# A change to a kernel

A Trainium2 kernel in raw Bass. Each change is traced through the code before it is run; then its result is given, and at the end why.

## The inputs

From the reference program:

~~~python
kernel_name = 'mk_recurrent_d1_jaxref_r8_36ad3b'
~~~

The reference program's inputs, by name, type and shape:

~~~text
L0_attn_X: float32 [2, 1024, 256]
L0_attn_S_n: float32 [2, 256]
L0_attn_W_Q: float32 [256, 256]
L0_attn_hh_b: float32 [256]
L0_attn_gn_weight: float32 [256]
L0_attn_gn_bias: float32 [256]
L0_ffn_Wr: float32 [32, 256]
L0_ffn_br: float32 [32]
L0_ffn_W1: float32 [32, 128, 256]
L0_ffn_W2: float32 [32, 256, 128]
L0_ffn_Ws1: float32 [256, 256]
L0_ffn_Ws2: float32 [256, 256]
~~~

## The kernel

This version passes the check below. Parts that the changes do not touch are left out, as marked.

~~~python
import numpy as np
import concourse.bass as bass
from concourse import mybir
from contextlib import ExitStack
from functools import partial
ALU = mybir.AluOpType
ACT = mybir.ActivationFunctionType
AX = mybir.AxisListType
F32 = mybir.dt.float32
F16 = mybir.dt.float16
I32 = mybir.dt.int32
P = 128
B, T, D = 2, 1024, 256
KC = D // P
E, M = 32, 128
SH = 256
NS = SH // M
N = NS + E
G, EG = 8, E // 8
KG, K = 4, 6
CH = 512
NCH = B * T // CH
J = CH // P
NT = B * T // P
NG, GW = 32, 8
PAIR = 2
ROPE = 64
WCOLS = D + D
RING = 4
HRING = 8
BODY = 8
LAG = 4
AHEAD = 4
MAGIC = 0x5f3759df
W_SCALE = 64.0
WQ_SCALE = 256.0
WR_SCALE = 64.0
SCALE = 2.5
MARK = 4.0
NONE = -1.0
def build(nc, x, wts, wr, br, wq, hh_b, gn_w, gn_b, cos, sin, ident, out, gates):
    with ExitStack() as ctx:
        def sb(name, shape, dt=F32):
            return ctx.enter_context(nc.sbuf_tensor(name, shape, dt))
        def sem(name):
            return ctx.enter_context(nc.semaphore(name))
        xs = sb("xs", [P, NT, D])
        xh = sb("xh", [P, 2, KC, B * T], F16)
# ... lines 49 to 69 left out
        id16 = sb("id16", [P, P], F16)
        power = sb("power", [P, J])
# ... lines 72 to 76 left out
        xn = sb("xn", [P, J, D])
        xn16 = sb("xn16", [P, 2, J, D], F16)
        stats = sb("stats", [P, J, 6])
        mv = sb("mv", [P, J, 2])
        vare = sb("vare", [P, J])
        rstd = sb("rstd", [P, J])
        nmean = sb("nmean", [P, J])
        shift = sb("shift", [P, J])
# ... lines 85 to 98 left out
        gate_t = sb("gate_t", [P, P])
# ... lines 100 to 112 left out
        ysl = sb("ysl", [P, 2, KC, CH])
        hp = ctx.enter_context(nc.psum_tensor("hp", [P, RING, CH], F32))
        acc = ctx.enter_context(nc.psum_tensor("acc", [P, KC, CH], F32))
        bank_a = ctx.enter_context(nc.psum_tensor("bank_a", [P, CH], F32))
        bank_b = ctx.enter_context(nc.psum_tensor("bank_b", [P, CH], F32))
        x_landed = [sem(f"x_landed{c}") for c in range(NCH)]
        router_landed = sem("router_landed")
        branch_landed = sem("branch_landed")
        consts_ready = sem("consts_ready")
        w_landed = [sem(f"w_landed{s}") for s in range(RING)]
        gate_landed = [sem(f"gate_landed{s}") for s in range(RING)]
        gate_stored = sem("gate_stored")
        out_stored = sem("out_stored")
        var_ready = sem("var_ready")
        rstd_ready = sem("rstd_ready")
        xn_hi_ready = sem("xn_hi_ready")
        xn_full_ready = sem("xn_full_ready")
        xn_ready = sem("xn_ready")
        xt_ready = sem("xt_ready")
        xh_ready = sem("xh_ready")
        logits_ready = sem("logits_ready")
        th_ready = sem("th_ready")
        gate_ready = sem("gate_ready")
# ... lines 136 to 162 left out
        ITERS = E // BODY
        BATCHES = NT - J + 1
        assert ITERS == J and BODY % RING == 0
        block = ctx.enter_context(nc.Block())
        def slot(k):
            return k % RING
        def looped(c):
            return 1, ITERS if c == 1 else ITERS - 1
        def routes(c):
            return c < NCH - 1
        def normalises(c, i):
            return c < NCH - 2 or (c == NCH - 2 and not (isinstance(i, int) and i == ITERS - 1))
        def branches(c):
            return 0 < c < NCH - 1
        def pair(c, i):
            return i + (c - 1) * ITERS
# ... lines 179 to 181 left out
        def splits(c, i, s):
            return c == 0 and not (isinstance(i, int) and i == ITERS - 1 and AHEAD + NS + i * BODY + s >= N)
        def iterate(engine, c, body):
            first, last = looped(c)
            body(c, 0)
            with engine.Fori(first, last) as i:
                body(c, i)
            for i in range(last, ITERS):
                body(c, i)
        def settle(engine, _):
            engine.drain()
        @block.sync
        def _(sp):
            def load_x(c):
                sp.dma_start(xs[:, c * J:(c + 1) * J, :], x[c].rearrange("j p d -> p j d"))\
                  .then_inc(x_landed[c], 16)
            def load_w(e, s):
                sp.dma_start(wst[:, s, :], wts[:, bass.ds(e * WCOLS, WCOLS)]).then_inc(w_landed[s], 16)
            load_x(0)
            for dst, src in ((id_sb[:, :], ident), (wr_sb[:, :, :], wr), (br_sb[:, :], br)):
                sp.dma_start(dst, src).then_inc(router_landed, 16)
            load_w(0, 0)
            load_w(1, 1)
            load_x(1)
            for e in range(2, RING):
                load_w(e, e)
            for e in range(RING, AHEAD + NS):
                sp.wait_ge(wlo_ready, e - RING + 1)
                load_w(e, slot(e))
            for dst, src in ((wq_sb[:, :, :], wq), (hb_sb[:, :], hh_b.partition_broadcast(P)),
                             (gw_sb[:, :], gn_w.partition_broadcast(P)), (gb_sb[:, :], gn_b.partition_broadcast(P)),
                             (cos_sb[:, :, :], cos), (sin_sb[:, :, :], sin)):
                sp.dma_start(dst, src).then_inc(branch_landed, 16)
            for c in range(2, NCH):
                load_x(c)
            def load_gate(c, e, s):
                sp.dma_start(gate_bc[:, s, :], gates[c, bass.ds(e, 1), :].broadcast_to([P, CH]))\
                  .then_inc(gate_landed[s], 16)
            def iteration(c, i):
                for s in range(BODY):
                    if not (isinstance(i, int) and i == 0 and s < RING):
                        sp.wait_ge(h_done, i * BODY + (c * N + NS + s - RING + 1))
                    elif c > 0:
                        sp.wait_ge(h_done, c * N + s - RING + 1)
                    load_gate(c, i * BODY + s, slot(s))
                    if splits(c, i, s):
                        e = AHEAD + NS + s
                        sp.wait_ge(wlo_ready, i * BODY + (e - RING + 1))
                        load_w(i * BODY + e, slot(e))
            for c in range(NCH):
                sp.wait_ge(gate_stored, 16 * J * (c + 1))
                iterate(sp, c, iteration)
        @block.gpsimd
        def _(pool):
            settled = partial(settle, pool)
            settled(nc.gpsimd.memset(power[:, :], -0.5))
            def row_rstd(n, nj):
                pool.wait_ge(var_ready, n + 1)
                settled(nc.gpsimd.tensor_tensor(rstd[:, 0:nj], vare[:, 0:nj], power[:, 0:nj], ALU.pow))
                nc.gpsimd.tensor_tensor(shift[:, 0:nj], nmean[:, 0:nj], rstd[:, 0:nj], ALU.mult)\
                  .then_inc(rstd_ready, 1)
            def low_x(n):
                pool.wait_ge(xn_hi_ready, n - 1)
                nc.gpsimd.tensor_tensor(xn16[:, 1, 0, :], xn[:, 0, :], xn16[:, 0, 0, :], ALU.subtract)\
                  .then_inc(xn_ready, 1)
            def newton():
                settled(nc.gpsimd.tensor_tensor(gnewt[:, :], grstd[:, :], grstd[:, :], ALU.mult))
                settled(nc.gpsimd.tensor_tensor(gnewt[:, :], gnewt[:, :], gvare[:, :], ALU.mult))
                settled(nc.gpsimd.tensor_scalar(gnewt[:, :], gnewt[:, :], -0.5, 1.5, ALU.mult, ALU.add))
                settled(nc.gpsimd.tensor_tensor(grstd[:, :], grstd[:, :], gnewt[:, :], ALU.mult))
            rows = lambda a: a[:, :].unsqueeze(1).broadcast_to([P, PAIR, D])
            def low(i, k):
                pool.wait_ge(hi_done, i * BODY + (k + 1))
                nc.gpsimd.tensor_tensor(hlo[:, k % HRING, :], hid[:, slot(k), :], hhi[:, k % HRING, :],
                                        ALU.subtract).then_inc(lo_done, 1)
            def iteration(c, i):
                q = pair(c, i)
                for s in range(BODY):
                    low(i, c * N + NS + s)
                    if scales(c, i):
                        if s == 0:
                            pool.wait_ge(seed_ready, q)
                            newton()
                        if s in (1, 2):
                            newton()
                        if s == 3:
                            by_group = hd[:, :, :].rearrange("p j (g w) -> p (j g) w", w=GW)
                            nc.gpsimd.tensor_tensor(hnorm[:, :, :].rearrange("p j (g w) -> p (j g) w", w=GW), by_group,
                                                    grstd[:, :].unsqueeze(2).broadcast_to([P, PAIR * NG, GW]),
                                                    ALU.mult).then_inc(hnorm_ready, 1)
                            settled(None)
                        if s == 5:
                            settled(nc.gpsimd.tensor_tensor(hnorm[:, :, :], hnorm[:, :, :], rows(gw_sb), ALU.mult))
                        if s == 6:
                            nc.gpsimd.tensor_tensor(hn[:, bass.ds((q - 1) * PAIR, PAIR), :], hnorm[:, :, :],
                                                    rows(gb_sb), ALU.add).then_inc(hn_ready, 1)
                    if s == 0 and normalises(c, i):
                        row_rstd(i + (c * J + 2), 1)
                    if s == 1 and normalises(c, i):
                        low_x(i + (c * J + 2))
            row_rstd(0, J)
            row_rstd(1, 1)
            for c in range(NCH):
                if c == 1:
                    pool.wait_ge(branch_landed, branch_consts)
                for u in range(NS):
                    low(0, c * N + u)
                iterate(pool, c, iteration)
        @block.scalar
        def _(act):
            def copy_x(n, t, nj):
                act.wait_ge(xt_ready, n + 1)
                for j in range(nj):
                    src = hp[:, j, :] if nj > 1 else bank_b[:, :]
                    last = nc.scalar.activation(
                        xh[:, :, :, bass.ds((t + j) * P, P)].rearrange("p h k t -> p (h k) t"),
                        src.bitcast(F16)[:, 0:2 * KC * P].rearrange("p (a t) -> p a t", t=P), ACT.Copy)
                last.then_inc(xh_ready, 1)
            def tanh_z(n, nj):
                act.wait_ge(logits_ready, n + 1)
                nc.scalar.activation(th[:, 0:nj, :].rearrange("p j e -> p (j e)"), bank_b[:, 0:nj * E], ACT.Tanh,
                                     scale=0.5 / WR_SCALE).then_inc(th_ready, 1)
            def store_gates(n, c, j, nj):
                act.wait_ge(gt_ready, n + 1)
                if nj == 1:
                    act.wait_ge(gate_stored, (n + (J - 1)) * 16)
                nc.scalar.activation(gate_t[0:nj * E, :], bank_a[0:nj * E, 0:P], ACT.Copy).then_inc(gts_ready, 1)
                act.wait_ge(gts_ready, n + 1)
                for q in range(nj):
                    act.dma_start(gates[c, :, bass.ds((j + q) * P, P)], gate_t[q * E:(q + 1) * E, :])\
                       .then_inc(gate_stored, 16)
            def normalise(n, t):
                act.wait_ge(rstd_ready, n + 1)
                act.wait_ge(xt_ready, n)
                nc.scalar.activation(xn[:, 0, :], xs[:, bass.ds(t, 1), :].squeeze(1), ACT.Identity,
                                     scale=rstd[:, 0:1], bias=shift[:, 0:1]).then_inc(xn_full_ready, 1)
                act.wait_ge(xn_full_ready, n - 1)
                nc.scalar.activation(xn16[:, 0, 0, :], xn[:, 0, :], ACT.Copy).then_inc(xn_hi_ready, 1)
            def split_w(e, s, landed):
                act.wait_ge(w_landed[s], landed)
                nc.scalar.activation(whi[:, bass.ds(e * WCOLS, WCOLS)], wst[:, s, :], ACT.Copy, scale=W_SCALE)\
                  .then_inc(whi_ready, 1)
            def half(i, k):
                act.wait_ge(h_done, i * BODY + (k + 1))
                nc.scalar.activation(hhi[:, k % HRING, :], hid[:, slot(k), :], ACT.Copy).then_inc(hi_done, 1)
            def step(c, i, u):
                k = c * N + u
                act.wait_ge(l1_done, i * BODY + (k + 1))
                if k >= RING or not (isinstance(i, int) and i == 0):
                    act.wait_ge(lo_done, i * BODY + (k - RING + 1))
                nc.scalar.activation(hid[:, slot(k), :], hp[:, slot(k), :], ACT.Relu).then_inc(relu_done, 1)
                act.wait_ge(relu_done, i * BODY + (k + 1))
                nc.scalar.activation(hid[:, slot(k), :], hid[:, slot(k), :], ACT.Square).then_inc(square_done, 1)
                if k > 0:
                    half(i, k - 1)
            def finish(c):
                for kc in range(KC):
                    act.wait_ge(acc_done, KC * c + kc + 1)
                    nc.scalar.activation(yth[:, kc, :], acc[:, kc, :], ACT.Tanh, scale=0.5 / W_SCALE)\
                      .then_inc(yth_ready, 1)
            def store(c):
                for h in range(2):
                    act.wait_ge(rows_ready, 2 * c + h + 1)
                    act.dma_start(out[c, 2 * h:2 * h + 2].rearrange("j p d -> p j d"),
                                  xs[:, c * J + 2 * h:c * J + 2 * h + 2, :]).then_inc(out_stored, 16)
            def iteration(c, i):
                q = pair(c, i)
                for s in range(BODY):
# ... lines 350 to 356 left out
                    if s == 4 and branches(c):
                        act.wait_ge(hpre_ready, q + 1)
                        nc.scalar.activation(hh[:, :, :], hpre[:, :, :], ACT.Tanh, scale=1.0 / WQ_SCALE)\
                          .then_inc(hh_ready, 1)
                    if s == 7 and routes(c):
                        store_gates(i + (c * J + 1), c + 1, i, 1)
                    if s == 6 and branches(c):
                        act.wait_ge(hd_ready, q + 1)
                        nc.scalar.activation(hh[:, :, :], hd[:, :, :], ACT.Square).then_inc(hsq_ready, 1)
                    if s == 7 and normalises(c, i):
                        copy_x(i + (c * J + 2), i + ((c + 1) * J + 1), 1)
                    for chunk, iter_, at in ((0, 0, 4), (1, 0, 7), (2, ITERS - 1, 4)):
                        if c == NCH - 1 and isinstance(i, int) and (i, s) == (iter_, at):
                            store(chunk)
                    if splits(c, i, s):
                        e = AHEAD + NS + s
                        split_w(i * BODY + e, slot(e), i * (16 * BODY // RING) + 16 * (e // RING + 1))
            act.wait_ge(router_landed, router_consts)
            nc.scalar.activation(id16[:, :], id_sb[:, :], ACT.Copy)
            nc.scalar.activation(brhi[:, :], br_sb[:, :], ACT.Copy, scale=WR_SCALE)
            nc.scalar.activation(wrhi[:, :, :], wr_sb[:, :, :], ACT.Copy, scale=WR_SCALE).then_inc(consts_ready, 1)
            for e in range(AHEAD):
                split_w(e, e, 16)
            copy_x(0, 0, J)
            tanh_z(0, J)
            for c in range(NCH):
                for u in range(NS):
                    step(c, 0, u)
                    if c == 0 and u == 0:
                        store_gates(0, 0, 0, J)
                        copy_x(1, J, 1)
                    if c == 0:
                        split_w(AHEAD + u, slot(AHEAD + u), 16 * ((AHEAD + u) // RING + 1))
                if c == 1:
                    act.wait_ge(branch_landed, branch_consts)
                    nc.scalar.activation(wqhi[:, :, :], wq_sb[:, :, :], ACT.Copy, scale=WQ_SCALE)\
                      .then_inc(wqhi_ready, 1)
                iterate(act, c, iteration)
            half(0, NCH * N - 1)
            finish(NCH - 1)
            store(NCH - 1)
            act.wait_ge(out_stored, 16 * 2 * NCH)
        @block.tensor
        def _(pe):
            def transpose_x(n, nj):
                pe.wait_ge(xn_ready, n + 1)
                if nj == 1:
                    pe.wait_ge(th_ready, n)
                for j in range(nj):
                    dst = (hp[:, j, :] if nj > 1 else bank_b[:, :]).bitcast(F16)
                    for half in range(2):
                        for kc in range(KC):
                            at = (half * KC + kc) * P
                            mm = nc.tensor.transpose(dst[:, at:at + P], xn16[:, half, j, kc * P:(kc + 1) * P],
                                                     id16[:, :])
                mm.then_inc(xt_ready, 1)
            def router(n, t, nj):
                pe.wait_ge(xh_ready, n + 1)
                for j in range(nj):
                    o = bank_b[:, j * E:(j + 1) * E]
                    cols = bass.ds((t + j) * P, P)
                    nc.tensor.matmul(o, ones[:, :], brhi[:, :], start=True, stop=False)
                    nc.tensor.matmul(o, ones[:, :], brlo[:, :], start=False, stop=False)
                    for kc in range(KC):
                        nc.tensor.matmul(o, xhi[:, kc, cols], wrlo[:, kc, :], start=False, stop=False)
                        nc.tensor.matmul(o, xlo[:, kc, cols], wrhi[:, kc, :], start=False, stop=False)
                        mm = nc.tensor.matmul(o, xhi[:, kc, cols], wrhi[:, kc, :], start=False, stop=(kc == KC - 1))
                mm.then_inc(logits_ready, 1)
            def transpose_gates(n, nj):
                pe.wait_ge(gate_ready, n + 1)
                if nj == 1:
                    pe.wait_ge(gts_ready, n)
                nc.tensor.transpose(bank_a[0:nj * E, 0:P], gate[:, 0:nj, :].rearrange("p j e -> p (j e)"),
                                    id_sb[:, :]).then_inc(gt_ready, 1)
            def queries(c, i):
                q = pair(c, i)
                pe.wait_ge(gts_ready, i + (c * J + 1))
                for j in range(PAIR):
                    o = bank_a[:, j * D:(j + 1) * D]
                    cols = bass.ds((q * PAIR + j) * P, P)
                    for kc in range(KC):
                        nc.tensor.matmul(o, xhi[:, kc, cols], wqhi[:, kc, :], start=(kc == 0), stop=False)
                        nc.tensor.matmul(o, xhi[:, kc, cols], wqlo[:, kc, :], start=False, stop=False)
                        mm = nc.tensor.matmul(o, xlo[:, kc, cols], wqhi[:, kc, :], start=False, stop=(kc == KC - 1))
                mm.then_inc(q_ready, 1)
            def first(c, i, u):
                k = c * N + u
                if k >= RING or not (isinstance(i, int) and i == 0):
                    pe.wait_ge(relu_done, i * BODY + (k - RING + 1))
                if c == 0:
                    pe.wait_ge(wlo_ready, i * BODY + (u + 1))
                cols = slice(c * CH, (c + 1) * CH)
                o = hp[:, slot(k), :]
                for kc in range(KC):
                    at = bass.ds(i * (BODY * WCOLS) + (u * WCOLS + kc * M), M)
                    nc.tensor.matmul(o, whi[:, at], xhi[:, kc, cols], start=(kc == 0), stop=False)
                    nc.tensor.matmul(o, whi[:, at], xlo[:, kc, cols], start=False, stop=False)
                    mm = nc.tensor.matmul(o, wlo[:, at], xhi[:, kc, cols], start=False, stop=(kc == KC - 1))
                mm.then_inc(l1_done, 1)
            def second(c, i, u):
                peeled = isinstance(i, int)
                if peeled and i == 0 and u < 0:
                    c, u = c - 1, u + N
                k = c * N + u
                pe.wait_ge(lo_done, i * BODY + (k + 1))
                begin, end = peeled and i == 0 and u == 0, peeled and u == N - 1
                for kc in range(KC):
                    if begin and c > 0:
                        pe.wait_ge(ysl_ready, KC * (c - 1) + kc + 1)
                    at = bass.ds(i * (BODY * WCOLS) + (u * WCOLS + D + kc * P), P)
                    o = acc[:, kc, :]
                    nc.tensor.matmul(o, whi[:, at], hhi[:, k % HRING, :], start=begin, stop=False, skip_group_check=True)
                    nc.tensor.matmul(o, whi[:, at], hlo[:, k % HRING, :], start=False, stop=False, skip_group_check=True)
                    mm = nc.tensor.matmul(o, wlo[:, at], hhi[:, k % HRING, :], start=False, stop=end,
                                          skip_group_check=True)
                    if end:
                        mm.then_inc(acc_done, 1)
            def transpose_rows(c):
                for kc in range(KC):
                    pe.wait_ge(ymix_ready, KC * c + kc + 1)
                    for h, dst in enumerate((bank_a, bank_b)):
                        for j in range(2):
                            at = (j * KC + kc) * P
                            tile = 2 * h + j
                            mm = nc.tensor.transpose(dst[:, at:at + P], ysl[:, c % 2, kc, tile * P:(tile + 1) * P],
                                                     id_sb[:, :])
                        if kc == KC - 1:
                            mm.then_inc(yt_ready, 1)
            def iteration(c, i):
                begins = isinstance(i, int) and i == 0
                n = i + (c * J + 1)
                for s in range(BODY):
                    u = NS + s
                    first(c, i, u)
                    if not (c == 0 and begins and u < LAG):
                        second(c, i, u - LAG)
                    if s == 0 and routes(c):
                        router(n, i + (c + 1) * J, 1)
                    if s == 1 and branches(c):
                        if c == 1 and begins:
                            pe.wait_ge(wqlo_ready, 1)
                        queries(c, i)
                    if s == 6 and normalises(c, i):
                        transpose_x(n + 1, 1)
                    if s == 6 and routes(c):
                        if branches(c):
                            pe.wait_ge(hpre_ready, pair(c, i) + 1)
                        transpose_gates(n, 1)
                    for chunk, iter_, at in ((0, 0, 0), (1, 0, 5), (2, ITERS - 1, 0)):
                        if c == NCH - 1 and isinstance(i, int) and (i, s) == (iter_, at):
                            if chunk == 0:
                                pe.wait_ge(gts_ready, BATCHES)
                                pe.wait_ge(th_ready, BATCHES)
                            else:
                                pe.wait_ge(rows_ready, 2 * chunk)
                            transpose_rows(chunk)
            pe.wait_ge(consts_ready, 2)
            transpose_x(0, J)
            router(0, 0, J)
            for u in range(NS):
                first(0, 0, u)
            transpose_gates(0, J)
            transpose_x(1, 1)
            for c in range(NCH):
                for u in range(NS) if c > 0 else ():
                    first(c, 0, u)
                    second(c, 0, u - LAG)
                iterate(pe, c, iteration)
            for u in range(N - LAG, N):
                second(NCH - 1, 0, u)
            pe.wait_ge(rows_ready, 2 * (NCH - 1))
            transpose_rows(NCH - 1)
        @block.vector
        def _(dve):
            settled = partial(settle, dve)
            def row_stats(n, t, nj):
                for j in range(nj):
                    last = nc.vector.bn_stats(stats[:, j, :], xs[:, bass.ds(t + j, 1), :].squeeze(1))
                settled(last)
                for j in range(nj):
                    last = nc.vector.bn_aggr(mv[:, j, :], stats[:, j, :])
                settled(last)
                nc.vector.tensor_scalar(nmean[:, 0:nj], mv[:, 0:nj, 0], -1.0, None, ALU.mult)
                nc.vector.tensor_scalar(vare[:, 0:nj], mv[:, 0:nj, 1], 1e-5, None, ALU.add).then_inc(var_ready, 1)
            def normalise(n, t, nj):
                dve.wait_ge(rstd_ready, n + 1)
                for j in range(nj):
                    last = nc.vector.tensor_scalar(xn[:, j, :], xs[:, bass.ds(t + j, 1), :].squeeze(1),
                                                   mv[:, j, 0:1], rstd[:, j:j + 1], ALU.subtract, ALU.mult)
                settled(last)
                if nj == 1:
                    dve.wait_ge(xt_ready, n)
                settled(nc.vector.tensor_copy(xn16[:, 0, 0:nj, :], xn[:, 0:nj, :]))
                nc.vector.tensor_tensor(xn16[:, 1, 0:nj, :], xn[:, 0:nj, :], xn16[:, 0, 0:nj, :], ALU.subtract)\
                  .then_inc(xn_ready, 1)
            def pick_groups(n, nj):
                dve.wait_ge(th_ready, n + 1)
                settled(nc.vector.tensor_scalar(ss[:, 0:nj, :], th[:, 0:nj, :], 0.5, 0.5, ALU.mult, ALU.add))
                s4 = ss[:, 0:nj, :].rearrange("p j (g e) -> p (j g) e", e=EG)
                pr = pairs[:, 0:nj * G, :]
                nc.vector.tensor_tensor(pr[:, :, 0:3], s4[:, :, 0:3], s4[:, :, 1:4], ALU.add)
                nc.vector.tensor_tensor(pr[:, :, 3:5], s4[:, :, 0:2], s4[:, :, 2:4], ALU.add)
                settled(nc.vector.tensor_tensor(pr[:, :, 5:6], s4[:, :, 0:1], s4[:, :, 3:4], ALU.add))
                settled(nc.vector.tensor_reduce(gsum[:, 0:nj, 0:G], pr.rearrange("p (j g) s -> p j g s", j=nj),
                                              AX.X, ALU.max))
                for j in range(nj):
                    last = nc.vector.max(top_g[:, j, :], gsum[:, j, 0:G])
                settled(last)
                settled(nc.vector.memset(top_g[:, 0:nj, KG:8], NONE))
                for j in range(nj):
                    last = nc.vector.match_replace(gmark[:, j, :], top_g[:, j, :], gsum[:, j, :], MARK)
                settled(last)
                settled(nc.vector.tensor_scalar(gmask[:, 0:nj, :], gmark[:, 0:nj, 0:G], MARK, None, ALU.is_ge))
                by_group = lambda a: a[:, 0:nj, 0:E].rearrange("p j (g e) -> p j g e", e=EG)
                settled(nc.vector.tensor_tensor(by_group(masked), by_group(ss),
                                              gmask[:, 0:nj, :].unsqueeze(3).broadcast_to([P, nj, G, EG]), ALU.mult))
            def pick_experts(n, nj):
                for j in range(nj):
                    last = nc.vector.max(top_e[:, j, :], masked[:, j, 0:E])
                settled(last)
                settled(nc.vector.memset(top_e[:, 0:nj, K:8], NONE))
                for j in range(nj):
                    last = nc.vector.match_replace(emark[:, j, :], top_e[:, j, :], masked[:, j, :], MARK)
                settled(last)
                settled(nc.vector.scalar_tensor_tensor(sel[:, 0:nj, :], emark[:, 0:nj, 0:E], MARK, ss[:, 0:nj, :],
                                                     ALU.is_ge, ALU.mult))
                settled(nc.vector.tensor_reduce(wsum[:, 0:nj], sel[:, 0:nj, :], AX.X, ALU.add))
                settled(nc.vector.tensor_scalar(wsum[:, 0:nj], wsum[:, 0:nj], 1e-20, None, ALU.add))
                settled(nc.vector.reciprocal(wrec[:, 0:nj], wsum[:, 0:nj]))
                if nj == 1:
                    dve.wait_ge(gt_ready, n)
                nc.vector.scalar_tensor_tensor(gate[:, 0:nj, :], sel[:, 0:nj, :], SCALE / W_SCALE ** 2,
                                               wrec[:, 0:nj].unsqueeze(2).broadcast_to([P, nj, E]),
                                               ALU.mult, ALU.mult).then_inc(gate_ready, 1)
# ... lines 591 to 605 left out
            def group_mean(c, i):
                dve.wait_ge(hh_ready, pair(c, i) + 1)
                settled(nc.vector.tensor_reduce(gmean[:, :], grouped(hh), AX.X, ALU.add))
                if scales(c, i):
                    dve.wait_ge(hnorm_ready, pair(c, i))
                nc.vector.scalar_tensor_tensor(grouped(hd), gmean[:, :].unsqueeze(2).broadcast_to([P, PAIR * NG, GW]),
                                               -1.0 / GW, grouped(hh), ALU.mult, ALU.add).then_inc(hd_ready, 1)
            def group_var(c, i):
                dve.wait_ge(hsq_ready, pair(c, i) + 1)
                settled(nc.vector.tensor_reduce(gvar[:, :], grouped(hh), AX.X, ALU.add))
                settled(nc.vector.tensor_scalar(gvare[:, :], gvar[:, :], 1.0 / GW, 1e-5, ALU.mult, ALU.add))
                settled(nc.vector.tensor_scalar(ghalf[:, :], gvare[:, :].bitcast(I32), 1, None,
                                              ALU.logical_shift_right))
                nc.vector.tensor_scalar(grstd[:, :].bitcast(I32), ghalf[:, :], -1.0, float(MAGIC),
                                        ALU.mult, ALU.add).then_inc(seed_ready, 1)
            def split_w(e, s):
                dve.wait_ge(whi_ready, e + 1)
                cols = bass.ds(e * WCOLS, WCOLS)
                nc.vector.scalar_tensor_tensor(wlo[:, cols], wst[:, s, :], W_SCALE, whi[:, cols],
                                               ALU.mult, ALU.subtract).then_inc(wlo_ready, 1)
            def step(c, i, u):
                k = c * N + u
                if c > 0 and isinstance(i, int) and i == 0 and u == LAG - 1:
                    finish_sum(c - 1)
                dve.wait_ge(square_done, i * BODY + (k + 1))
                h = hid[:, slot(k), :]
                if u < NS:
                    nc.vector.tensor_scalar(h, h, 1.0 / W_SCALE ** 2, None, ALU.mult).then_inc(h_done, 1)
                else:
                    e = u - NS
                    dve.wait_ge(gate_landed[slot(e)], i * (16 * BODY // RING) + 16 * ((c * E + e) // RING + 1))
                    nc.vector.tensor_tensor(h, h, gate_bc[:, slot(e), :], ALU.mult).then_inc(h_done, 1)
            def finish_sum(c):
                if c > 1:
                    dve.wait_ge(yt_ready, 2 * (c - 1))
                for kc in range(KC):
                    dve.wait_ge(yth_ready, KC * c + kc + 1)
                    nc.vector.scalar_tensor_tensor(ysl[:, c % 2, kc, :], yth[:, kc, :], 1.0, acc[:, kc, :],
                                                   ALU.add, ALU.mult).then_inc(ysl_ready, 1)
            def mix(c):
                b, part = c // (NCH // B), c % (NCH // B)
                dve.wait_ge(hn_ready, NT // B // PAIR * (b + 1))
                tiles = hn[:, :, :].rearrange("p (b j k) d -> p b j k d", b=B, k=KC)
                for kc in range(KC):
                    dve.wait_ge(ysl_ready, KC * c + kc + 1)
                    branch = tiles[:, b, :, kc, part * P:(part + 1) * P].rearrange("p j q -> p q j")
                    y = ysl[:, c % 2, kc, :].rearrange("p (q j) -> p q j", j=J)
                    nc.vector.scalar_tensor_tensor(y, y, 0.5 / W_SCALE, branch, ALU.mult, ALU.mult)\
                      .then_inc(ymix_ready, 1)
            def finish_rows(c):
                for h, src in enumerate((bank_a, bank_b)):
                    dve.wait_ge(yt_ready, 2 * c + h + 1)
                    rows = xs[:, c * J + 2 * h:c * J + 2 * h + 2, :]
                    nc.vector.tensor_tensor(rows, src[:, :].rearrange("p (j d) -> p j d", j=2), rows, ALU.add)\
                      .then_inc(rows_ready, 1)
            def iteration(c, i):
                n = i + (c * J + 1)
                for s in range(BODY):
                    step(c, i, NS + s)
                    if s == 0 and normalises(c, i):
                        dve.wait_ge(xn_ready, n + 1)
                        row_stats(n + 1, i + ((c + 1) * J + 1), 1)
                    if s == 1 and routes(c):
                        pick_groups(n, 1)
                    if s == 2 and routes(c):
                        pick_experts(n, 1)
                    if s == 3 and branches(c):
# ... lines 673 to 687 left out
                    if splits(c, i, s):
                        e = AHEAD + NS + s
                        split_w(i * BODY + e, slot(e))
            nc.vector.memset(gsum[:, :, G:2 * G], NONE)
            nc.vector.memset(ones[:, :], 1.0)
            nc.vector.memset(masked[:, :, E:E + 8], NONE)
            dve.wait_ge(x_landed[0], 16)
            row_stats(0, 0, J)
            dve.wait_ge(consts_ready, 1)
            nc.vector.scalar_tensor_tensor(brlo[:, :], br_sb[:, :], WR_SCALE, brhi[:, :], ALU.mult, ALU.subtract)
            nc.vector.scalar_tensor_tensor(wrlo[:, :, :], wr_sb[:, :, :], WR_SCALE, wrhi[:, :, :],
                                           ALU.mult, ALU.subtract).then_inc(consts_ready, 1)
            normalise(0, 0, J)
            for e in range(AHEAD):
                split_w(e, e)
            dve.wait_ge(x_landed[1], 16)
            row_stats(1, J, 1)
            normalise(1, J, 1)
            pick_groups(0, J)
            pick_experts(0, J)
            for c in range(2, NCH):
                dve.wait_ge(x_landed[c], 16)
            for c in range(NCH):
                for u in range(NS):
                    step(c, 0, u)
                    if c == 0:
                        split_w(AHEAD + u, slot(AHEAD + u))
                if c == 1:
                    dve.wait_ge(wqhi_ready, 1)
                    nc.vector.tensor_scalar(hbs[:, :], hb_sb[:, :], WQ_SCALE, None, ALU.mult)
                    nc.vector.scalar_tensor_tensor(wqlo[:, :, :], wq_sb[:, :, :], WQ_SCALE, wqhi[:, :, :],
                                                   ALU.mult, ALU.subtract).then_inc(wqlo_ready, 1)
                iterate(dve, c, iteration)
            finish_sum(NCH - 1)
            mix(NCH - 1)
            finish_rows(NCH - 1)
def kernel(L0_attn_X, L0_attn_S_n, L0_attn_W_Q, L0_attn_hh_b, L0_attn_gn_weight, L0_attn_gn_bias,
           L0_ffn_Wr, L0_ffn_br, L0_ffn_W1, L0_ffn_W2, L0_ffn_Ws1, L0_ffn_Ws2):
    import concourse.bacc as bacc
    from concourse.bass_utils import run_bass_kernel_spmd
    arr = lambda a: np.asarray(a)
    flat = np.ascontiguousarray
    w1 = np.concatenate([arr(L0_ffn_Ws1).reshape(NS, M, D), arr(L0_ffn_W1)])
    w2 = np.concatenate([arr(L0_ffn_Ws2).reshape(D, NS, M).transpose(1, 0, 2), arr(L0_ffn_W2)])
    w1 = w1.reshape(N, M, KC, P).transpose(3, 0, 2, 1).reshape(P, N, D)
    w2 = w2.transpose(2, 0, 1)
    inv_freq = np.float32(1.0) / np.power(np.float32(10000.0), np.arange(0, ROPE, 2, dtype=np.float32) / np.float32(ROPE))
    angle = np.repeat(np.arange(T, dtype=np.float32)[:, None] * inv_freq.astype(np.float32)[None, :], 2, axis=1)
    by_tile = lambda a: flat(a.astype(np.float32).reshape(T // P, P, ROPE).transpose(1, 0, 2))
    sign = np.tile(np.array([-1.0, 1.0]), ROPE // 2)
    arrays = {
        "x": flat(arr(L0_attn_X).reshape(NCH, J, P, D)),
        "wts": flat(np.concatenate([w1, w2], axis=2).reshape(P, N * WCOLS)),
        "wr": flat(arr(L0_ffn_Wr).T.reshape(KC, P, E).transpose(1, 0, 2)),
        "br": arr(L0_ffn_br).reshape(1, E),
        "wq": flat(arr(L0_attn_W_Q).reshape(KC, P, D).transpose(1, 0, 2)),
        "hh_b": arr(L0_attn_hh_b),
        "gn_w": arr(L0_attn_gn_weight),
        "gn_b": arr(L0_attn_gn_bias),
        "cos": by_tile(np.cos(angle.astype(np.float64))),
        "sin": by_tile(np.sin(angle.astype(np.float64)) * sign),
        "ident": np.eye(P, dtype=np.float32),
    }
    nc = bacc.Bacc("TRN2", target_bir_lowering=False, num_devices=1)
    args = [nc.dram_tensor(f"in_{k}", a.shape, F32, kind="ExternalInput").ap() for k, a in arrays.items()]
    out = nc.dram_tensor("out", (NCH, J, P, D), F32, kind="ExternalOutput").ap()
    gates = nc.dram_tensor("gates", (NCH, E, CH), F32, kind="Internal").ap()
    build(nc, *args, out, gates)
    r = run_bass_kernel_spmd(nc, [{f"in_{k}": a for k, a in arrays.items()}], core_ids=[0])
    return r.results[0]["out"].reshape(B, T, D)
~~~

## The check

Each version is built for the chip and then run in the instruction-level simulator with its race detector on. The run must end, and the outputs must be finite and agree with the reference within bounds. A version can fail by a data race, a semaphore race, a deadlock, NaN or inf, wrong values, a read of memory that it has not written, or a refusal by the build. The simulator fills memory that was never written with NaN and refuses most reads of bytes that still belong to an earlier tile. The race detector takes semaphore waits and drains, with what follows from them, as order. Queue order serves between TensorE's matmuls and transposes, except in the row-tile case below; on another engine it does not order a compute instruction's write after an earlier compute instruction's read, whatever the distance. It also counts as data races, when nothing orders them, two engines on one PSUM bank and 32-partition quadrant, reads included; two matmuls from different row tiles of one tiling mode into one bank and quadrant; and two Pool instructions in which different Q7 cores both read or both write the same 16 partitions, the cores being counted from each operand's start partition. A wait on an engine's compute instruction covers its earlier compute instructions. Most reads of SBUF or PSUM bytes last written under another tensor's name are refused, padding included.

## Change 1, to the kernel above

~~~diff
--- before.py
+++ after.py
@@ -116,6 +116,7 @@
         bank_a = ctx.enter_context(nc.psum_tensor("bank_a", [P, CH], F32))
         bank_b = ctx.enter_context(nc.psum_tensor("bank_b", [P, CH], F32))
         x_landed = [sem(f"x_landed{c}") for c in range(NCH)]
+        x_rest_landed = sem("x_rest_landed")
         router_landed = sem("router_landed")
         branch_landed = sem("branch_landed")
         consts_ready = sem("consts_ready")
@@ -125,8 +126,8 @@
         out_stored = sem("out_stored")
         var_ready = sem("var_ready")
         rstd_ready = sem("rstd_ready")
+        xn_full_ready = sem("xn_full_ready")
         xn_hi_ready = sem("xn_hi_ready")
-        xn_full_ready = sem("xn_full_ready")
         xn_ready = sem("xn_ready")
         xt_ready = sem("xt_ready")
         xh_ready = sem("xh_ready")
@@ -197,7 +198,9 @@
                   .then_inc(x_landed[c], 16)
             def load_w(e, s):
                 sp.dma_start(wst[:, s, :], wts[:, bass.ds(e * WCOLS, WCOLS)]).then_inc(w_landed[s], 16)
-            load_x(0)
+            for h, landed in enumerate((x_landed[0], x_rest_landed)):
+                sp.dma_start(xs[:, 2 * h:2 * h + 2, :], x[0, 2 * h:2 * h + 2].rearrange("j p d -> p j d"))\
+                  .then_inc(landed, 16)
             for dst, src in ((id_sb[:, :], ident), (wr_sb[:, :, :], wr), (br_sb[:, :], br)):
                 sp.dma_start(dst, src).then_inc(router_landed, 16)
             load_w(0, 0)
@@ -229,7 +232,7 @@
                         sp.wait_ge(wlo_ready, i * BODY + (e - RING + 1))
                         load_w(i * BODY + e, slot(e))
             for c in range(NCH):
-                sp.wait_ge(gate_stored, 16 * J * (c + 1))
+                sp.wait_ge(gate_stored, 16 * (J * c + 1))
                 iterate(sp, c, iteration)
         @block.gpsimd
         def _(pool):
@@ -237,11 +240,15 @@
             settled(nc.gpsimd.memset(power[:, :], -0.5))
             def row_rstd(n, nj):
                 pool.wait_ge(var_ready, n + 1)
-                settled(nc.gpsimd.tensor_tensor(rstd[:, 0:nj], vare[:, 0:nj], power[:, 0:nj], ALU.pow))
-                nc.gpsimd.tensor_tensor(shift[:, 0:nj], nmean[:, 0:nj], rstd[:, 0:nj], ALU.mult)\
-                  .then_inc(rstd_ready, 1)
-            def low_x(n):
-                pool.wait_ge(xn_hi_ready, n - 1)
+                power_op = nc.gpsimd.tensor_tensor(rstd[:, 0:nj], vare[:, 0:nj], power[:, 0:nj], ALU.pow)
+                if isinstance(n, int) and n < 2:
+                    power_op.then_inc(rstd_ready, 1)
+                else:
+                    settled(power_op)
+                    nc.gpsimd.tensor_tensor(shift[:, 0:nj], nmean[:, 0:nj], rstd[:, 0:nj], ALU.mult)\
+                      .then_inc(rstd_ready, 1)
+            def low_x(t):
+                pool.wait_ge(xn_hi_ready, t + 1)
                 nc.gpsimd.tensor_tensor(xn16[:, 1, 0, :], xn[:, 0, :], xn16[:, 0, 0, :], ALU.subtract)\
                   .then_inc(xn_ready, 1)
             def newton():
@@ -278,7 +285,7 @@
                     if s == 0 and normalises(c, i):
                         row_rstd(i + (c * J + 2), 1)
                     if s == 1 and normalises(c, i):
-                        low_x(i + (c * J + 2))
+                        low_x(i + ((c + 1) * J + 1))
             row_rstd(0, J)
             row_rstd(1, 1)
             for c in range(NCH):
@@ -289,14 +296,12 @@
                 iterate(pool, c, iteration)
         @block.scalar
         def _(act):
-            def copy_x(n, t, nj):
-                act.wait_ge(xt_ready, n + 1)
-                for j in range(nj):
-                    src = hp[:, j, :] if nj > 1 else bank_b[:, :]
-                    last = nc.scalar.activation(
-                        xh[:, :, :, bass.ds((t + j) * P, P)].rearrange("p h k t -> p (h k) t"),
-                        src.bitcast(F16)[:, 0:2 * KC * P].rearrange("p (a t) -> p a t", t=P), ACT.Copy)
-                last.then_inc(xh_ready, 1)
+            def copy_x(t, src):
+                act.wait_ge(xt_ready, t + 1)
+                nc.scalar.activation(
+                    xh[:, :, :, bass.ds(t * P, P)].rearrange("p h k t -> p (h k) t"),
+                    src.bitcast(F16)[:, 0:2 * KC * P].rearrange("p (a t) -> p a t", t=P), ACT.Copy)\
+                  .then_inc(xh_ready, 1)
             def tanh_z(n, nj):
                 act.wait_ge(logits_ready, n + 1)
                 nc.scalar.activation(th[:, 0:nj, :].rearrange("p j e -> p (j e)"), bank_b[:, 0:nj * E], ACT.Tanh,
@@ -304,19 +309,20 @@
             def store_gates(n, c, j, nj):
                 act.wait_ge(gt_ready, n + 1)
                 if nj == 1:
-                    act.wait_ge(gate_stored, (n + (J - 1)) * 16)
+                    act.wait_ge(gate_stored, n * 16)
                 nc.scalar.activation(gate_t[0:nj * E, :], bank_a[0:nj * E, 0:P], ACT.Copy).then_inc(gts_ready, 1)
                 act.wait_ge(gts_ready, n + 1)
-                for q in range(nj):
-                    act.dma_start(gates[c, :, bass.ds((j + q) * P, P)], gate_t[q * E:(q + 1) * E, :])\
-                       .then_inc(gate_stored, 16)
+                act.dma_start(gates[c, :, bass.ds(j * P, nj * P)].rearrange("e (j p) -> j e p", p=P), gate_t[0:nj * E, :])\
+                   .then_inc(gate_stored, 16)
+            def high_x(t, j):
+                act.wait_ge(xn_full_ready, t + 1)
+                nc.scalar.activation(xn16[:, 0, j, :], xn[:, j, :], ACT.Copy).then_inc(xn_hi_ready, 1)
             def normalise(n, t):
                 act.wait_ge(rstd_ready, n + 1)
-                act.wait_ge(xt_ready, n)
+                act.wait_ge(xt_ready, t)
                 nc.scalar.activation(xn[:, 0, :], xs[:, bass.ds(t, 1), :].squeeze(1), ACT.Identity,
                                      scale=rstd[:, 0:1], bias=shift[:, 0:1]).then_inc(xn_full_ready, 1)
-                act.wait_ge(xn_full_ready, n - 1)
-                nc.scalar.activation(xn16[:, 0, 0, :], xn[:, 0, :], ACT.Copy).then_inc(xn_hi_ready, 1)
+                high_x(t, 0)
             def split_w(e, s, landed):
                 act.wait_ge(w_landed[s], landed)
                 nc.scalar.activation(whi[:, bass.ds(e * WCOLS, WCOLS)], wst[:, s, :], ACT.Copy, scale=W_SCALE)\
@@ -364,7 +370,7 @@
                         act.wait_ge(hd_ready, q + 1)
                         nc.scalar.activation(hh[:, :, :], hd[:, :, :], ACT.Square).then_inc(hsq_ready, 1)
                     if s == 7 and normalises(c, i):
-                        copy_x(i + (c * J + 2), i + ((c + 1) * J + 1), 1)
+                        copy_x(i + ((c + 1) * J + 1), bank_b[:, :])
                     for chunk, iter_, at in ((0, 0, 4), (1, 0, 7), (2, ITERS - 1, 4)):
                         if c == NCH - 1 and isinstance(i, int) and (i, s) == (iter_, at):
                             store(chunk)
@@ -375,16 +381,23 @@
             nc.scalar.activation(id16[:, :], id_sb[:, :], ACT.Copy)
             nc.scalar.activation(brhi[:, :], br_sb[:, :], ACT.Copy, scale=WR_SCALE)
             nc.scalar.activation(wrhi[:, :, :], wr_sb[:, :, :], ACT.Copy, scale=WR_SCALE).then_inc(consts_ready, 1)
-            for e in range(AHEAD):
+            split_w(0, 0, 16)
+            for j in range(J):
+                high_x(j, j)
+            split_w(1, 1, 16)
+            for j in range(J):
+                copy_x(j, hp[:, j, :])
+            for e in range(2, AHEAD):
                 split_w(e, e, 16)
-            copy_x(0, 0, J)
             tanh_z(0, J)
             for c in range(NCH):
                 for u in range(NS):
                     step(c, 0, u)
                     if c == 0 and u == 0:
                         store_gates(0, 0, 0, J)
-                        copy_x(1, J, 1)
+                        act.wait_ge(xt_ready, J)
+                        high_x(J, 0)
+                        copy_x(J, bank_b[:, :])
                     if c == 0:
                         split_w(AHEAD + u, slot(AHEAD + u), 16 * ((AHEAD + u) // RING + 1))
                 if c == 1:
@@ -398,21 +411,17 @@
             act.wait_ge(out_stored, 16 * 2 * NCH)
         @block.tensor
         def _(pe):
-            def transpose_x(n, nj):
-                pe.wait_ge(xn_ready, n + 1)
-                if nj == 1:
-                    pe.wait_ge(th_ready, n)
-                for j in range(nj):
-                    dst = (hp[:, j, :] if nj > 1 else bank_b[:, :]).bitcast(F16)
-                    for half in range(2):
-                        for kc in range(KC):
-                            at = (half * KC + kc) * P
-                            mm = nc.tensor.transpose(dst[:, at:at + P], xn16[:, half, j, kc * P:(kc + 1) * P],
-                                                     id16[:, :])
+            def transpose_x(t, j, dst):
+                pe.wait_ge(xn_ready, t + 1)
+                for half in range(2):
+                    for kc in range(KC):
+                        at = (half * KC + kc) * P
+                        mm = nc.tensor.transpose(dst.bitcast(F16)[:, at:at + P],
+                                                 xn16[:, half, j, kc * P:(kc + 1) * P], id16[:, :])
                 mm.then_inc(xt_ready, 1)
-            def router(n, t, nj):
-                pe.wait_ge(xh_ready, n + 1)
-                for j in range(nj):
+            def router(t, nj):
+                for j in range(nj):
+                    pe.wait_ge(xh_ready, t + (j + 1))
                     o = bank_b[:, j * E:(j + 1) * E]
                     cols = bass.ds((t + j) * P, P)
                     nc.tensor.matmul(o, ones[:, :], brhi[:, :], start=True, stop=False)
@@ -491,13 +500,14 @@
                     if not (c == 0 and begins and u < LAG):
                         second(c, i, u - LAG)
                     if s == 0 and routes(c):
-                        router(n, i + (c + 1) * J, 1)
+                        router(i + (c + 1) * J, 1)
                     if s == 1 and branches(c):
                         if c == 1 and begins:
                             pe.wait_ge(wqlo_ready, 1)
                         queries(c, i)
                     if s == 6 and normalises(c, i):
-                        transpose_x(n + 1, 1)
+                        pe.wait_ge(th_ready, n + 1)
+                        transpose_x(i + ((c + 1) * J + 1), 0, bank_b[:, :])
                     if s == 6 and routes(c):
                         if branches(c):
                             pe.wait_ge(hpre_ready, pair(c, i) + 1)
@@ -511,12 +521,14 @@
                                 pe.wait_ge(rows_ready, 2 * chunk)
                             transpose_rows(chunk)
             pe.wait_ge(consts_ready, 2)
-            transpose_x(0, J)
-            router(0, 0, J)
+            for j in range(J):
+                transpose_x(j, j, hp[:, j, :])
+            router(0, J)
             for u in range(NS):
                 first(0, 0, u)
             transpose_gates(0, J)
-            transpose_x(1, 1)
+            pe.wait_ge(th_ready, 1)
+            transpose_x(J, 0, bank_b[:, :])
             for c in range(NCH):
                 for u in range(NS) if c > 0 else ():
                     first(c, 0, u)
@@ -531,6 +543,8 @@
             settled = partial(settle, dve)
             def row_stats(n, t, nj):
                 for j in range(nj):
+                    if nj == J and j % 2 == 0:
+                        dve.wait_ge(x_rest_landed if j else x_landed[0], 16)
                     last = nc.vector.bn_stats(stats[:, j, :], xs[:, bass.ds(t + j, 1), :].squeeze(1))
                 settled(last)
                 for j in range(nj):
@@ -541,14 +555,12 @@
             def normalise(n, t, nj):
                 dve.wait_ge(rstd_ready, n + 1)
                 for j in range(nj):
-                    last = nc.vector.tensor_scalar(xn[:, j, :], xs[:, bass.ds(t + j, 1), :].squeeze(1),
-                                                   mv[:, j, 0:1], rstd[:, j:j + 1], ALU.subtract, ALU.mult)
-                settled(last)
-                if nj == 1:
-                    dve.wait_ge(xt_ready, n)
-                settled(nc.vector.tensor_copy(xn16[:, 0, 0:nj, :], xn[:, 0:nj, :]))
-                nc.vector.tensor_tensor(xn16[:, 1, 0:nj, :], xn[:, 0:nj, :], xn16[:, 0, 0:nj, :], ALU.subtract)\
-                  .then_inc(xn_ready, 1)
+                    nc.vector.tensor_scalar(xn[:, j, :], xs[:, t + j, :], mv[:, j, 0:1], rstd[:, j:j + 1],
+                                            ALU.subtract, ALU.mult).then_inc(xn_full_ready, 1)
+                for j in range(nj):
+                    dve.wait_ge(xn_hi_ready, t + j + 1)
+                    nc.vector.tensor_tensor(xn16[:, 1, j, :], xn[:, j, :], xn16[:, 0, j, :], ALU.subtract)\
+                      .then_inc(xn_ready, 1)
             def pick_groups(n, nj):
                 dve.wait_ge(th_ready, n + 1)
                 settled(nc.vector.tensor_scalar(ss[:, 0:nj, :], th[:, 0:nj, :], 0.5, 0.5, ALU.mult, ALU.add))
@@ -635,18 +647,18 @@
                     e = u - NS
                     dve.wait_ge(gate_landed[slot(e)], i * (16 * BODY // RING) + 16 * ((c * E + e) // RING + 1))
                     nc.vector.tensor_tensor(h, h, gate_bc[:, slot(e), :], ALU.mult).then_inc(h_done, 1)
-            def finish_sum(c):
+            def finish_sum(c, kcs=range(KC)):
                 if c > 1:
                     dve.wait_ge(yt_ready, 2 * (c - 1))
-                for kc in range(KC):
+                for kc in kcs:
                     dve.wait_ge(yth_ready, KC * c + kc + 1)
                     nc.vector.scalar_tensor_tensor(ysl[:, c % 2, kc, :], yth[:, kc, :], 1.0, acc[:, kc, :],
                                                    ALU.add, ALU.mult).then_inc(ysl_ready, 1)
-            def mix(c):
+            def mix(c, kcs=range(KC)):
                 b, part = c // (NCH // B), c % (NCH // B)
                 dve.wait_ge(hn_ready, NT // B // PAIR * (b + 1))
                 tiles = hn[:, :, :].rearrange("p (b j k) d -> p b j k d", b=B, k=KC)
-                for kc in range(KC):
+                for kc in kcs:
                     dve.wait_ge(ysl_ready, KC * c + kc + 1)
                     branch = tiles[:, b, :, kc, part * P:(part + 1) * P].rearrange("p j q -> p q j")
                     y = ysl[:, c % 2, kc, :].rearrange("p (q j) -> p q j", j=J)
@@ -663,7 +675,7 @@
                 for s in range(BODY):
                     step(c, i, NS + s)
                     if s == 0 and normalises(c, i):
-                        dve.wait_ge(xn_ready, n + 1)
+                        dve.wait_ge(xn_ready, n + J)
                         row_stats(n + 1, i + ((c + 1) * J + 1), 1)
                     if s == 1 and routes(c):
                         pick_groups(n, 1)
@@ -691,20 +703,21 @@
             nc.vector.memset(gsum[:, :, G:2 * G], NONE)
             nc.vector.memset(ones[:, :], 1.0)
             nc.vector.memset(masked[:, :, E:E + 8], NONE)
-            dve.wait_ge(x_landed[0], 16)
             row_stats(0, 0, J)
             dve.wait_ge(consts_ready, 1)
             nc.vector.scalar_tensor_tensor(brlo[:, :], br_sb[:, :], WR_SCALE, brhi[:, :], ALU.mult, ALU.subtract)
             nc.vector.scalar_tensor_tensor(wrlo[:, :, :], wr_sb[:, :, :], WR_SCALE, wrhi[:, :, :],
                                            ALU.mult, ALU.subtract).then_inc(consts_ready, 1)
             normalise(0, 0, J)
-            for e in range(AHEAD):
-                split_w(e, e)
+            split_w(0, 0)
+            split_w(1, 1)
             dve.wait_ge(x_landed[1], 16)
             row_stats(1, J, 1)
-            normalise(1, J, 1)
+            split_w(2, 2)
+            split_w(3, 3)
             pick_groups(0, J)
             pick_experts(0, J)
+            normalise(1, J, 1)
             for c in range(2, NCH):
                 dve.wait_ge(x_landed[c], 16)
             for c in range(NCH):
@@ -718,8 +731,9 @@
                     nc.vector.scalar_tensor_tensor(wqlo[:, :, :], wq_sb[:, :, :], WQ_SCALE, wqhi[:, :, :],
                                                    ALU.mult, ALU.subtract).then_inc(wqlo_ready, 1)
                 iterate(dve, c, iteration)
-            finish_sum(NCH - 1)
-            mix(NCH - 1)
+            for kc in range(KC):
+                finish_sum(NCH - 1, (kc,))
+                mix(NCH - 1, (kc,))
             finish_rows(NCH - 1)
 def kernel(L0_attn_X, L0_attn_S_n, L0_attn_W_Q, L0_attn_hh_b, L0_attn_gn_weight, L0_attn_gn_bias,
            L0_ffn_Wr, L0_ffn_br, L0_ffn_W1, L0_ffn_W2, L0_ffn_Ws1, L0_ffn_Ws2):
~~~

### Trace

1. Hunks in order.
 - New semaphore `x_rest_landed`; `xn_full_ready` is declared earlier.
 - SP: chunk 0 of x arrives as two DMAs, xs tiles 0-1 and 2-3.
 - SP: the gate wait becomes `16 * (J * c + 1)`.
 - Pool: `row_rstd` for n < 2 increments `rstd_ready` on the power op and omits `shift`; `low_x` counts by tile.
 - ACT: `copy_x` handles one tile; `store_gates` issues one DMA; `high_x` is new and writes xn16[:,0,j]; the prologue is reordered.
 - PE: `transpose_x` and `router` count per tile; the th_ready wait moves to the callers.
 - DVE: `row_stats` waits on the halves; `normalise` is split with ACT; the loop wait becomes `n + J`; the prologue is reordered; `finish_sum` and `mix` interleave at the end.

2. x loads. `xs[:, 2*h:2*h+2, :]` takes x[0, 2h:2h+2] as [P,2,D] on both sides. Does anything read tiles 2-3 early? `row_stats(0,0,J)` waits x_landed[0] at j=0 and x_rest_landed at j=2. Each semaphore carries one DMA of 16, so neither wait can be filled by the other DMA. Later readers of tiles 0-3 are on DVE, or follow it. Closed.

3. Gate stores. Batch 0 now posts 16 rather than 64. Batch n waits `gate_stored >= n*16`, so only one store is in flight: n=1 needs 16, n=12 needs 192. SP needs 16 at c=0, 80 at c=1 (batches 0-4), 144 at c=2 and 208 at c=3; there are 13 batches, and 13*16 = 208. The counts agree.
 Is the layout right? The destination `"e (j p) -> j e p"` is [4,32,128] for J and [1,32,128] for one; the source is gate_t[0:128] or gate_t[0:32]. Row q*E+e goes to gates[c,e,(j+q)P+p], as before. The ranks differ (3 against 2) with equal element counts and the same walking order; the destination's strides 128 and 512 do not merge. The Trainium skill's DMA rules limit the SBUF side to partitions in dim 0, which gate_t keeps, with contiguous 512-byte runs. Whether the builder demands equal shapes is not shown, so a small risk remains.

4. Prologue rstd. Pool's memset of `power` is drained. row_rstd(0,4) waits var_ready 1, writes rstd and increments to 1. DVE normalise(0) reads mv and rstd. Does row_rstd(1,1) overwrite rstd[:,0] too early? It waits var_ready 2, incremented in DVE's row_stats(1), after normalise(0); that wait covers the earlier DVE reads. The omitted drain is harmless too, since no Pool op reads this rstd, and the chain rstd_ready 1 → DVE → var_ready 2 puts the first write before the second. `shift` is unused for n < 2, because DVE uses mv. In the loop the smallest n is 2, so the drained branch with `shift` runs; an expression n also takes that branch.

5. mv on DVE: queue order alone does not protect a later bn_aggr write from normalise(0)'s read. The last low op is preceded by `dve.wait_ge(xn_hi_ready, t + j + 1)`, =4, given by ACT after xn_full_ready 4, which completes all four tensor_scalars. row_stats(1) is therefore ordered after them. Likewise normalise(1) waits xn_hi_ready 5 before row_stats(2).

6. xn and xn16 in the prologue. DVE incs xn_full_ready 1..4; ACT `high_x(j, j)` waits j+1, writes xn16[:,0,j] and incs xn_hi_ready 1..4; DVE subtracts into xn16[:,1,j], xn_ready 1..4; PE transposes tile j at xn_ready j+1.
 Tile 4 reuses slot 0.
 - xn[:,0,:]: ACT's old read is covered by xn_hi_ready; DVE's own old read is ended by drains in pick_groups.
 - xn16[:,0,0]: ACT waits `xt_ready, J`, so four transposes are done, and xn_ready 1 stands behind the first of them, covering DVE's read.
 - xn16[:,1,0]: DVE waits xn_hi_ready 5, which follows xt_ready 4.
 All three reuses are ordered.

7. Loop counts. At c=0, i=0 the tile is t=5. The ACT call to normalise lies partly left out (lines 350-356), with unchanged signature `(n, t)`; n=2, t=5 is the matching pair. It waits rstd_ready 3 and xt_ready 5 (tiles 0-4), incs xn_full_ready to 6, and high_x(5,0) waits 6. low_x: `i + ((c + 1) * J + 1)` = 5, wait xn_hi_ready 6, inc xn_ready 6. transpose_x(5) waits 6; copy_x(5) waits xt_ready 6; router at i=1 has t=5 and waits xh_ready 6. Router at i=0 has t=4 and waits 5, from the prologue's copy_x(J). At c=1, i=2: t=11 and every wait is 12. The last normalised tile is c=2, i=2, t=15: waits of 16, and the next router, i=3, t=15, waits xh_ready 16.
 DVE: `xn_ready, n + J`; i=0 gives 5, i=1 gives 6, c=1 i=0 gives 9: always tile t-1 finished. From 6 on that comes from Pool's low_x, after row_rstd's reads of vare and nmean, and after ACT's reads of rstd and shift through xn_hi_ready. Closed.

8. Do mixed incrementers make a semaphore race? xn_full_ready: DVE 1-5, then ACT 6 on; ACT has waited 5 before. xn_ready: DVE 1-5, then Pool 6, which follows xn_hi_ready 6, ACT's xt_ready 5 and PE's xn_ready 5. Each handover is ordered by a wait.

9. PSUM. The transposes use hp banks 0-3, while ACT copies earlier banks; one hp slot is a whole 2 KiB bank. Router writes bank_b while hp is being copied. `first(0,0,0)` overwrites hp bank 0: router's last wait is xh_ready 4, so ACT's reads are finished. transpose_x(J) into bank_b: `pe.wait_ge(th_ready, 1)` stands before it; in the loop `th_ready, n + 1` does, as formerly. Nothing else touches bank_b in the prologue.

10. Deadlock in the reordered prologue?
 - ACT: consts, split_w(0), high_x 0-3, split_w(1), copy_x 0-3, split_w 2-3, tanh_z, step 0, store_gates(0), high_x(4), copy_x(4).
 - DVE: stats, normalise(0), split_w 0-1, row_stats(1), split_w 2-3, picks, normalise(1).
 - PE: transposes, router, first 0 and 1, transpose_gates, transpose_x(4).
 high_x needs only normalise's first loop. DVE's split_w(2) needs ACT past copy_x(3), which needs PE on xn_ready 4, already given. tanh_z needs router. step 0 needs wlo_ready 1. store_gates needs pick_experts, which needs th_ready 1. high_x(4) needs normalise(1)'s tensor_scalar, issued before DVE waits xn_hi_ready 5. PE's transpose_x(4) then has xn_ready 5. No step waits on a later one. SP's load_w(4) needs only wlo_ready 1, so w_landed[0] reaches 32.

11. End: finish_sum(3,(0,)), mix(3,(0,)), then kc=1. ysl_ready waits are 7 and 8, each incremented just before; ymix_ready stays 7, 8. yt_ready 4 is waited before ysl[:,1] is rewritten. yth and acc for kc=1 lie apart from kc=0, and ACT on acc bank 1 does not meet DVE on bank 0, since each DVE read follows ACT's read of that kc.

12. Weighing. No race, miscount or cycle was found. The riskiest access is tile 4's reuse of xn16 slot 0 by two engines, closed by `act.wait_ge(xt_ready, J)` with `dve.wait_ge(xn_hi_ready, t + j + 1)`. The residual doubt is the rank mismatch of the gate-store DMA and the unseen ACT lines. The forecast is a pass.

Verdict before the run: it passes the check (chance of passing: 87 in 100).

### Result

The version passed the check.

## Why change 1 passed

A near version failed with a semaphore race:

~~~text
SemaphoreRace: DVE (I-5419) waits for semaphore $100 x_landed0 >= 16, which can be met by SP (I-52) (incremented it to 16) and also by SP (I-53) (incremented it to 32): on hardware the wait may pass after either.
~~~

From that version to this one:

~~~diff
--- before.py
+++ after.py
@@ -117,4 +117,5 @@
         bank_b = ctx.enter_context(nc.psum_tensor("bank_b", [P, CH], F32))
         x_landed = [sem(f"x_landed{c}") for c in range(NCH)]
+        x_rest_landed = sem("x_rest_landed")
         router_landed = sem("router_landed")
         branch_landed = sem("branch_landed")
@@ -198,7 +199,7 @@
             def load_w(e, s):
                 sp.dma_start(wst[:, s, :], wts[:, bass.ds(e * WCOLS, WCOLS)]).then_inc(w_landed[s], 16)
-            for h in range(2):
+            for h, landed in enumerate((x_landed[0], x_rest_landed)):
                 sp.dma_start(xs[:, 2 * h:2 * h + 2, :], x[0, 2 * h:2 * h + 2].rearrange("j p d -> p j d"))\
-                  .then_inc(x_landed[0], 16)
+                  .then_inc(landed, 16)
             for dst, src in ((id_sb[:, :], ident), (wr_sb[:, :, :], wr), (br_sb[:, :], br)):
                 sp.dma_start(dst, src).then_inc(router_landed, 16)
@@ -543,6 +544,6 @@
             def row_stats(n, t, nj):
                 for j in range(nj):
-                    if isinstance(t, int) and t + j < J and j % 2 == 0:
-                        dve.wait_ge(x_landed[0], 8 * (j + 2))
+                    if nj == J and j % 2 == 0:
+                        dve.wait_ge(x_rest_landed if j else x_landed[0], 16)
                     last = nc.vector.bn_stats(stats[:, j, :], xs[:, bass.ds(t + j, 1), :].squeeze(1))
                 settled(last)
~~~

The easiest place to break was the split load of chunk 0. Two SP DMAs now fill `xs[:, 2 * h:2 * h + 2, :]`, and DVE's `row_stats(0, 0, J)` starts on tiles 0-1 before it asks for tiles 2-3.

In the near version both DMAs ended in `.then_inc(x_landed[0], 16)`, and DVE waited `8 * (j + 2)`: 16 at j=0, 32 at j=2. The message says the wait for `x_landed0 >= 16` can be met by I-52 or by I-53. Those are the two half loads, since no other instruction increments that semaphore: `load_x` is called only for chunks 1 to 3.

The DMA page supports this: a DMA's semaphore counts engine completions, DMAs on one queue are not ordered at completion, and two in flight on one semaphore can fill each other's count. A value of 16 therefore does not show that the first half has landed.

Here `enumerate((x_landed[0], x_rest_landed))` gives each half its own semaphore, and `dve.wait_ge(x_rest_landed if j else x_landed[0], 16)` waits for the matching one. Each reaches 16 only through its own DMA.

The reuse of slot 0 for tile 4 is also ordered, by `act.wait_ge(xt_ready, J)` before `high_x(J, 0)` and by DVE's wait on `xn_hi_ready` 5.

On a chip. No chip run of this version is shown, and a pass in the simulator leaves that open.

The trace in hindsight. The forecast was right. Step 2 decided it: "Each semaphore carries one DMA of 16", which is the fact that separates this version from the near one.

Step 11 states nothing false, but its "since each DVE read follows ACT's read of that kc" is not the whole reason: that order keeps the two engines apart within a bank, and ACT's read of bank 1 against DVE's of bank 0 is safe because `acc[:, kc, :]` puts each kc in its own 2 KiB bank, which the step also says. So the conclusion stands and no number changes.

The counts recomputed hold: 13 batches, 13*16 = 208; the last tile is 15, with waits of 16 on its own xn, xt and xh counts.

The pass settles step 3's doubt, that the builder accepts the gate store's differing ranks. Step 7 matched `(n, t)` of ACT's left-out call by guess. It is also false where it says of tile 11 "every wait is 12": that holds for the waits on tile 11's own xn, xt and xh counts, while ACT's `normalise` waits `rstd_ready` 9 and `xt_ready` 11, and PE waits `th_ready` 8 before the transpose. These counts agree with the code, so nothing else changes. Step 9's "Nothing else touches bank_b in the prologue" leaves out ACT's reads in `tanh_z` and `copy_x(J, bank_b[:, :])`; the second waits `xt_ready` 5, and the next router waits `xh_ready` 5, so it is ordered too.

To carry over. When one load is split into several DMAs so that a reader can start on the first part, check that each part in flight has its own semaphore: a threshold below the full total on a shared one does not tell which part has landed.
